# A change to a kernel

A Trainium2 kernel in raw Bass for eight cores. Each change is traced through the code before it is run; then its result is given, and at the end why.

## The inputs

From the reference program:

~~~python
kernel_name = 'mk_seq_postln_d2_jaxref_r8_f47f8d'
~~~

The reference program's inputs, by name, type and shape, before any split over the cores:

~~~text
L0_attn_x: float32 [4, 512, 256]
L0_attn_q_a_w: float32 [256, 192]
L0_attn_q_a_ln_w: float32 [192]
L0_attn_q_b_w: float32 [192, 3072]
L0_attn_kv_a_w: float32 [256, 128]
L0_attn_kv_a_ln_w: float32 [64]
L0_attn_kv_b_w: float32 [64, 4096]
L0_attn_o_w: float32 [2048, 256]
L0_ffn_gate_w: int32 [1024, 256]
L0_ffn_gate_scale: float32 [1024]
L0_ffn_up_w: int32 [1024, 256]
L0_ffn_up_scale: float32 [1024]
L0_ffn_down_w: int32 [256, 1024]
L0_ffn_down_scale: float32 [256]
L1_attn_w_qkv: float32 [256, 768]
L1_attn_w_out: float32 [256, 256]
L1_ffn_up_kernel: float32 [256, 1024]
L1_ffn_up_bias: float32 [1024]
L1_ffn_down_kernel: float32 [1024, 256]
L1_ffn_down_bias: float32 [256]
~~~

## The kernel

This version passes the check below. Parts that the changes do not touch are left out, as marked.

~~~python
from contextlib import ExitStack
import numpy as np
import concourse.bass as bass
from concourse import mybir
F32 = mybir.dt.float32
BF16 = mybir.dt.bfloat16
F32R = mybir.dt.float32r
U32 = mybir.dt.uint32
ALU = mybir.AluOpType
ACT = mybir.ActivationFunctionType
AX = mybir.AxisListType
P = 128
NCORES = 8
B, T, D = 4, 512, 256
SHARE = NCORES // B
TT = T // P
KD = D // P
H = 16
NP = H // 2
LN_EPS, RMS_EPS = 1e-5, 1e-6
NOPE, ROPE, VH, LAT, QL = 128, 64, 128, 64, 192
# ... lines 22 to 26 left out
QOFF = (0, P, 0, 0)
PT_ROW = (TT - 1) * P
# ... lines 29 to 35 left out
GH = H // GROUPS
I = 1024
KI = I // P
ZERO = 128.0
HD = D // H
OWN = P // SHARE
TO = T // SHARE
TOT = TO // P
HALF = T // 2
ROWS = 32
HG = P // ROWS
NG = H // HG
# ... lines 48 to 58 stand in the diff
BUFS = 4
LAG0, LAG1 = 3, 4
# ... lines 61 to 67 stand in the diff
C_SEL, C_SELPAD, C_DEN, C_SIGN, C_HALF = C_BF, C_BF + OWN, C_BF + OWN + 2 * P, C_BF + OWN + 3 * P, C_BF + OWN + 3 * P + 1
C_ALL = C_HALF + 1
V_GATE, V_UP, V_BIAS, V_LNQ, V_ALL = 0, KI, 2 * KI, 3 * KI, 3 * KI + 2
R_DOWN, R_BIAS, R_LNKV, R_ALL = 0, D, 2 * D, 2 * D + LAT
class Chain:
    def __init__(self, engine, sem):
        self.engine, self.sem, self.n = engine, sem, 0
# ... lines 75 to 79 left out
class Norm:
    def __init__(self, sem, stage):
# ... lines 82 to 86 left out
        self.ln_done = sem(stage + "_ln_done")
class Prep:
    def __init__(self, sem):
        self.consts_loaded = sem("consts_loaded")
        self.bf_ready = sem("bf_ready")
        self.warm = sem("warm")
        self.root_chain = sem("root_chain")
# ... lines 94 to 100 stand in the diff
        self.wk_loaded = sem("wk_loaded")
        self.wv_loaded = sem("wv_loaded")
# ... lines 103 to 113 left out
        self.l1w_loaded = sem("l1w_loaded")
# ... lines 115 to 124 left out
        self.fp4_step = [sem(f"fp4_step{m}") for m in range(2)]
        self.fp4_offsets = sem("fp4_offsets")
# ... lines 127 to 150 left out
        self.maxed = sem(stage + "_maxed")
        self.exped = sem(stage + "_exped")
        self.probs_T = sem(stage + "_probs_T")
        self.pT_copied = [sem(stage + f"_pT{i}_copied") for i in range(3)]
        self.pv_done = sem(stage + "_pv_done")
        self.inverted = sem(stage + "_inverted")
# ... lines 157 to 161 left out
        self.scaled = sem(stage + "_scaled")
# ... lines 163 to 171 left out
class Mha(Norm):
    def __init__(self, sem, stage):
        Norm.__init__(self, sem, stage)
        self.proj_out = sem(stage + "_proj_out")
# ... lines 176 to 198 stand in the diff
        self.ctx_kept = sem(stage + "_ctx_kept")
        self.sums_out = sem(stage + "_sums_out")
        self.inverted = sem(stage + "_inverted")
        self.sums_spread = sem(stage + "_sums_spread")
        self.ctx_ready = sem(stage + "_ctx_ready")
def build(nc, w, out):
    ctx = ExitStack()
    with ctx:
        def sb(name, shape, dt=F32):
            return ctx.enter_context(nc.sbuf_tensor(name, shape, dt))
        def sem(name):
# ... lines 210 to 220 stand in the diff
        warm_bf = res[:, 0, :].bitcast(BF16)
        bn6 = sb("bn6", [P, TT, 6])
        mv = sb("mv", [P, TT, 2])
        lnv = sb("lnv", [P, TT])
        rstd = sb("rstd", [P, TT])
        late = sb("late", [P, 2 * KD * I + 2 * KD * NG * P + KD * D + NG * D])
        ident, ident_bf = consts[:, C_IDENT:C_IDENT + P], consts_bf[:, C_IDENT:C_IDENT + P]
        causal_bf = consts_bf[:, C_CAUSAL:C_CAUSAL + P]
        ownrow_bf = consts_bf[:, C_OWNROW:C_OWNROW + 2 * P]
        owncol_bf = consts_bf[:, C_OWNCOL:C_OWNCOL + OWN]
# ... lines 231 to 237 stand in the diff
        lnkv = prows[:, R_LNKV:R_LNKV + LAT]
        eps_ln, eps_rms = eps[:, 0:1], eps[:, 1:2]
        arena = sb("arena", [P, 25988])
        arena_r = sb("arena_r", [P, 14336], F32R)
        def view(memory, at, dims):
            v = memory[:, at:at + int(np.prod(dims))]
            names = "abcd"[:len(dims)]
            if len(dims) == 1:
                return v
            return v.rearrange(f"p ({' '.join(names)}) -> p {' '.join(names)}", **dict(zip(names, dims)))
        class At:
            def __init__(self, memory, at=0):
                self.memory, self.at = memory, at
            def take(self, dims):
                v = view(self.memory, self.at, dims)
                self.at += int(np.prod(dims))
                assert self.at <= self.memory.shape[1], (self.at, dims)
                return v
# ... lines 256 to 262 stand in the diff
        assert H * QL <= 2 * n4 <= H * QL + GH * D
        a, r = At(arena), At(arena_r)
        w_hi, w_lo = r.take([NP, 2, 2, P]), r.take([NP, 2, P])
        qn_hi, qn_lo = r.take([2, T]), r.take([2, T])
        codes_at = r.at
# ... lines 268 to 272 left out
        a.at = pT_at.at
# ... lines 274 to 290 left out
        amax, steps4, floor4, unit4, back4 = (a.take([2, NB]) for _ in range(5))
# ... lines 292 to 295 left out
        q_at = r.at
        gate = f.take([BUFS, HALF])
        h_whole = f.take([BUFS, HALF])
        o = At(arena, fp4_at)
        offsets = [o.take([NB, BS]) for _ in range(2)]
# ... lines 301 to 314 stand in the diff
        ctx1 = f.take([NG, TO])
        ctx1n = f.take([NG, TO])
        inverse_rows = f.take([2, TOT * HG, ROWS])
        newton4 = f.take([4, TT])
        assert f.at <= fp4_at
        def w4_natural(m):
# ... lines 321 to 333 stand in the diff
            return bank[6 + i % 2][:, TO:TO + TOT * HG]
        def inverse_of(i):
            return bank[6 + i % 2][:, TO + TOT * HG:TO + 2 * TOT * HG]
# ... lines 337 to 345 stand in the diff
        m1, f1, m2, f2 = Mla(sem, "mla"), Ffn(sem, "ffn0"), Mha(sem, "mha"), Ffn(sem, "ffn1")
        stored = sem("stored")
        block = ctx.enter_context(nc.Block())
        @block.sync
        def _(sp):
            sp.dma_start(xT[:], w["xT"]).then_inc(g.xT_loaded, 16)
            sp.dma_start(wqa, w["wqa"]).then_inc(g.qa_loaded, 16)
            sp.dma_start(lnkv, w["prows"][:, R_LNKV:R_LNKV + LAT].broadcast_to([P, LAT])).then_inc(g.tables_loaded, 16)
# ... lines 354 to 369 left out
            for i in range(GROUPS):
                of = slice(GH * i, GH * i + GH)
                sp.dma_start(owT[:, of, :], w["owT"][:, of, :]).then_inc(g.ow_loaded[i], 16)
            sp.dma_start(consts[:, C_OWNROW:C_ALL], w["consts"][:, C_OWNROW:C_ALL]).then_inc(g.consts_rest, 16)
            sp.dma_start(prows[:, 0:R_LNKV], w["prows"][:, 0:R_LNKV].broadcast_to([P, R_LNKV])).then_inc(g.prows_loaded, 16)
            sp.dma_start(x_tok[:], w["x_tok"]).then_inc(g.x_loaded, 16)
            sp.wait_ge(g.folded, GROUPS)
            sp.dma_start(fp4[0], w["fp4_up"]).then_inc(g.fp4_loaded[0], 16)
# ... lines 378 to 384 stand in the diff
                sp.dma_start(out[:, t, :], x_tok[:, t, :]).then_inc(stored, 16)
            sp.wait_ge(stored, 16 * TOT)
        @block.gpsimd
# ... lines 388 to 394 stand in the diff
                m, part = divmod(part, CAST_PARTS)
                if part == 0:
                    pool.wait_ge(g.ints_loaded[m], 16)
                of = slice(part * KD * I // CAST_PARTS, (part + 1) * KD * I // CAST_PARTS)
                pool.tensor_scalar(codes[m][:, of], codes[m][:, of].bitcast(F32), -ZERO, None, ALU.add).then_inc(g.ints_cast, 1)
            for n in range(NP):
                for hh in range(2):
                    for q in range(TT):
                        pool.wait_ge(m1.inverted, 3 * (2 * n + hh) + (1, 1, 2, 3)[q])
# ... lines 404 to 406 left out
                    if n == hh == 0:
                        for m, name in enumerate(("gate_codes", "up_codes", "down_codes")):
                            pool.dma_start(codes[m], w[name]).then_inc(g.ints_loaded[m], 16)
# ... lines 410 to 415 stand in the diff
            root = Chain(pool, g.root_chain)
            def newton(z, half, tiles, nth):
                of = slice(half * tiles // 2, (half + 1) * tiles // 2)
# ... lines 419 to 422 left out
                for step in range(ROOT_STEPS):
# ... lines 424 to 428 left out
                    root.did(pool.tensor_scalar(t, t, 1.5, None, ALU.add))
                    root.wait()
                    if step < ROOT_STEPS - 1:
# ... lines 432 to 451 stand in the diff
                pool.tensor_scalar(fp4[m], fp4[m], FP4_MAX / 2, -FP4_MAX / 2, ALU.min, ALU.max).then_inc(g.fp4_step[m], 1)
            def fp4_scale(m):
                pool.wait_ge(g.fp4_step[m], 4)
                blocks = fp4[m].rearrange("p (n k) -> p n k", k=BS)
                pool.tensor_tensor(blocks, blocks, back4[:, m, :].unsqueeze(2).broadcast_to([P, NB, BS]), ALU.mult)\
# ... lines 457 to 465 stand in the diff
            for m in range(2):
                pool.wait_ge(g.fp4_rounded, BACK_PARTS * (m + 1))
                pool.tensor_copy(w4_natural(m), offsets[m].rearrange("p n k -> p (n k)")).then_inc(g.fp4_ready, 1)
        @block.tensor
        def _(pe):
            def transposed(z, source, half, ready):
                for t in (2 * half, 2 * half + 1):
                    pe.wait_ge(ready, t + 1)
                    for k in range(KD):
                        at = k * HALF + t % 2 * P
                        last = pe.transpose(bank[half][:, at:at + P], source[:, t, k * P:(k + 1) * P], ident)
                last.then_inc(z.xs_T, 1)
# ... lines 478 to 632 left out
            def ffn(z, halves, inputs, hidden, ups, downs, lag):
                steps = halves * KI
                for u in range(steps + lag):
# ... lines 636 to 638 left out
                    if u < steps:
# ... lines 640 to 644 left out
                        for m, weights in enumerate(ups):
                            to = bank[2 + u % BUFS][:, m * HALF:(m + 1) * HALF]
# ... lines 647 to 658 left out
                    for t in range(2):
                        for part in range(2):
                            to, first, end = (bank[6 + half], 0, 1) if halves == 2 else (bank[6 + t], t, t)
                            last = pe.matmul(to[:, t * D:(t + 1) * D],
                                             hidden[:, (u - lag) % BUFS, part, t * P:(t + 1) * P], downs[:, i, :],
                                             start=(i == part == 0 and t == first), stop=(i == KI - 1 and part == 1 and t == end))
                        if halves == 1 and i == KI - 1 and t == 0:
                            last.then_inc(z.h_used, 1)
                    last.then_inc(z.h_used, 1)
# ... lines 668 to 750 stand in the diff
                    last = pe.matmul(sums1_of(i)[:, t * HG:(t + 1) * HG], ctx1[:, i, t * P:(t + 1) * P], den_rows[:, ::ROWS],
                                     start=True, stop=True)
                last.then_inc(z.sums_out, 1)
            def spread(i):
                pe.wait_ge(z.inverted, 2 * i + 2)
                for t in range(TOT):
                    last = pe.matmul(spread1_of(i)[:, t * P:(t + 1) * P],
# ... lines 758 to 787 stand in the diff
                    for i in groups:
                        last = pe.matmul(bank[t][:, 0:D], ctx1n[:, i, t * P:(t + 1) * P], wo1[:, i, :],
# ... lines 790 to 798 stand in the diff
            projected((NG - 1,))
            keep_busy(BUSY[0])
            pe.wait_ge(m2.res_done, TOT)
            for t in range(TOT):
                pe.wait_ge(m2.ln_done, t + 1)
# ... lines 804 to 810 left out
        def _(act):
            act.dma_start(params[:], w["params"]).then_inc(g.params_loaded, 16)
            copy = lambda to, src, scale=1.0: act.activation(to, src, ACT.Copy, scale=scale)
            act.preload_act_table_set("natural_log_exp_and_others")
            def inverse_deviation(z, half, tiles, nth):
# ... lines 816 to 819 left out
                act.activation(rstd[:, of], lnv[:, of], ACT.Exp, scale=-0.5).then_inc(z.rstd_ready, 1)
# ... lines 821 to 823 left out
            for t in range(TT):
                act.wait_ge(z.qa_out, t + 1)
# ... lines 826 to 832 stand in the diff
            act.wait_ge(z.rms_log, 2)
            act.activation(rms, lnr, ACT.Exp, scale=-0.5).then_inc(z.rms_ready, 1)
# ... lines 835 to 900 left out
                        nope(n + 1, 1)
# ... lines 902 to 910 stand in the diff
                copy(inputs[0][:, :, half * HALF:(half + 1) * HALF], banked(half)).then_inc(z.xT_hi, 1)
            def high_hidden(z, u, hidden):
# ... lines 913 to 915 left out
                copy(hidden[:, u % BUFS, 0, :], h_whole[:, u % BUFS, :]).then_inc(z.h_hi, 1)
# ... lines 917 to 919 left out
            for u in range(2 * KI + 1):
                if u < 2 * KI:
                    act.wait_ge(z.h_in, u + 1)
                    act.activation(gate[:, u % BUFS, :], bank[2 + u % BUFS][:, 0:HALF], ACT.Silu,
                                   scale=params[:, V_GATE + u % KI:V_GATE + u % KI + 1]).then_inc(z.gated, 1)
# ... lines 925 to 929 left out
            z = m2
# ... lines 931 to 984 stand in the diff
            copy(ctx1[:, NG - 1, :], ctx1_of(NG - 1)).then_inc(z.ctx_kept, 1)
# ... lines 986 to 988 left out
            for t in range(TOT):
                act.wait_ge(z.xs_T, t + 1)
                copy(x_parts1[0][:, :, t * P:(t + 1) * P], bank[t][:, 0:D].rearrange("p (k c) -> p k c", k=KD)).then_inc(z.xT_hi, 1)
            act.preload_act_table_set("gelu_apprx_tanh_and_others")
            for u in range(KI + 1):
                if u < KI:
# ... lines 995 to 997 left out
                    act.activation(h_whole[:, u % BUFS, :], bank[2 + u % BUFS][:, 0:TO], ACT.Gelu_apprx_tanh,
                                   bias=params[:, V_BIAS + u:V_BIAS + u + 1]).then_inc(z.h_whole, 1)
# ... lines 1000 to 1005 left out
        def _(dve):
# ... lines 1007 to 1146 left out
            def fp4_back(part):
                m, part = divmod(part, BACK_PARTS)
                cols = slice(part * KD * I // BACK_PARTS, (part + 1) * KD * I // BACK_PARTS)
                dve.wait_ge(g.fp4_step[m], 5)
                dve.transpose(offsets[m].rearrange("p n k -> p (n k)")[:, cols], fp4[m][:, cols]).then_inc(g.fp4_rounded, 1)
# ... lines 1152 to 1251 left out
            sums(1)
            statistics(z, 1, TT)
# ... lines 1254 to 1317 stand in the diff
                dve.wait_ge(z.proj_out, t + 1)
                dve.tensor_tensor(res[:, t, :], bank[t][:, 0:D], x_own[:, t, :], ALU.add).then_inc(z.res_done, 1)
# ... lines 1320 to 1378 left out
    twice = np.concatenate([q_b, q_b[P:]], axis=0)
# ... lines 1380 to 1393 left out
    for name, at in (("wq1", 0), ("wk1", D)):
        heads = qkv[:, at:at + D].reshape(D, H, 1, HD)
        shared[name] = _tiled(np.concatenate([heads, heads], axis=2).reshape(D, H * ROWS))
    shared["wv1"] = _tiled(qkv[:, 2 * D:])
# ... lines 1398 to 1404 left out
    for core in range(NCORES):
        batch, share = divmod(core, SHARE)
        maps.append(dict(shared, x_tok=np.ascontiguousarray(_tiled(x[batch])), xT=np.ascontiguousarray(_tiled(x[batch].T)),
                         consts=_constants(share)))
# ... lines 1409 to 1416 left out
    for core in range(NCORES):
# ... lines 1418 to 1421 left out
~~~

## The check

Each version is built for the chip and then run in the instruction-level simulator with its race detector on. The run must end, and the outputs must be finite and agree with the reference within bounds. A version can fail by a data race, a semaphore race, a deadlock, NaN or inf, wrong values, a read of memory that it has not written, or a refusal by the build. The simulator fills memory that was never written with NaN and refuses most reads of bytes that still belong to an earlier tile.

## Change 1, to the kernel above

~~~diff
--- before.py
+++ after.py
@@ -48,11 +48,13 @@
 KEYS = tuple(2 * P * (t + 1) for t in range(TOT))
 SPAN = tuple(TO - OWN * j for j in range(TT))
 PT_BUFS = 2 * HG
+PAIRS1 = H // 2
 BS = 32
 AMAX_PARTS = 4
 BACK_PARTS = 4
-OFFSET_PARTS, PAUSE = 4, 2
-BACK_AT = (4, 5, 6, 7, 10, 11, 12, 13)
+OFFSET_PARTS = 4
+EARLY_ROUNDS, ROUND_PARTS = 2, 8
+BACKS = (0, 0, 1, 1, 1, 1, 1, 3)
 NB = 2048 // BS
 ROUND = 1.5 * 2.0 ** 22
 FP4_MAX = 6.0
@@ -61,7 +63,6 @@
 NEG = -3.0e38
 ROOT_GUESS, ROOT_STEPS = 1.835257e-20, 3
 CAST_PARTS = 8
-CLEAR_PARTS = 4
 CAST_FROM = 6
 WARM, BUSY = 10, (9, 2, 5)
 C_IDENT, C_CAUSAL, C_OWNROW, C_OWNCOL, C_BF = 0, P, 2 * P, 4 * P, 4 * P + OWN
@@ -94,7 +95,7 @@
         self.var_safe = sem("var_safe")
         self.guessed = sem("guessed")
         self.cleared = sem("cleared")
-        self.apart_cleared = sem("apart_cleared")
+        self.even_ready = sem("even_ready")
         self.xT_loaded = sem("xT_loaded")
         self.qa_loaded = sem("qa_loaded")
         self.params_loaded = sem("params_loaded")
@@ -176,23 +177,23 @@
         self.xs_T = sem(stage + "_xs_T")
         self.xT_ready = sem(stage + "_xT_ready")
         self.own_T = sem(stage + "_own_T")
+        self.own_T_first = sem(stage + "_own_T_first")
+        self.own_T_second = sem(stage + "_own_T_second")
         self.own_out = sem(stage + "_own_out")
-        self.ownT_d = sem(stage + "_ownT_d")
         self.own_kept = sem(stage + "_own_kept")
         self.q_out = sem(stage + "_q_out")
         self.k_out = sem(stage + "_k_out")
         self.v_out = sem(stage + "_v_out")
         self.q_first = sem(stage + "_q_first")
         self.q_ready = sem(stage + "_q_ready")
-        self.q_apart_d = sem(stage + "_q_apart_d")
-        self.q_apart_a = sem(stage + "_q_apart_a")
         self.k_first = sem(stage + "_k_first")
         self.k_ready = sem(stage + "_k_ready")
         self.v_ready = sem(stage + "_v_ready")
         self.rows_out = sem(stage + "_rows_out")
         self.maxed = sem(stage + "_maxed")
         self.exped = sem(stage + "_exped")
-        self.probs_T = sem(stage + "_probs_T")
+        self.first_T = sem(stage + "_first_T")
+        self.second_T = sem(stage + "_second_T")
         self.pT_first = sem(stage + "_pT_first")
         self.pT_second = sem(stage + "_pT_second")
         self.pv_done = sem(stage + "_pv_done")
@@ -210,11 +211,11 @@
             return ctx.enter_context(nc.semaphore(name))
         consts = sb("consts", [P, C_ALL])
         consts_bf = sb("consts_bf", [P, C_BF], BF16)
-        zeros_bf = sb("zeros_bf", [P, 2 * P], BF16)
         params = sb("params", [P, V_ALL])
         prows = sb("prows", [P, R_ALL])
         eps = sb("eps", [P, 2])
         lnq_s = sb("lnq_s", [P, 2])
+        even_scale = sb("even_scale", [P, 1])
         x_tok = sb("x_tok", [P, TT, D])
         xT = sb("xT", [P, KD, T])
         res = sb("res", [P, TT, D])
@@ -231,7 +232,7 @@
         sel = consts[:, C_SEL:C_SEL + OWN]
         selpad = consts[:, C_SELPAD:C_SELPAD + 2 * P].rearrange("p (a c) -> p a c", a=2)
         den_rows = consts[:, C_DEN:C_DEN + P]
-        sign, half_scale = consts[:, C_SIGN:C_SIGN + 1], consts[:, C_HALF:C_HALF + 1]
+        sign, odd_scale = consts[:, C_SIGN:C_SIGN + 1], consts[:, C_HALF:C_HALF + 1]
         lnq = params[:, V_LNQ:V_LNQ + 2]
         down_scale = prows[:, R_DOWN:R_DOWN + D]
         down_bias = prows[:, R_BIAS:R_BIAS + D]
@@ -256,7 +257,7 @@
         n4 = KD * I
         l = At(late)
         fp4 = [l.take([n4]) for _ in range(2)]
-        wq1, wk1 = l.take([KD, NG * P]), l.take([KD, NG * P])
+        wq1, wk1 = l.take([KD, 2 * P]), l.take([KD, 2 * P])
         wv1, wo1 = l.take([KD, D]), l.take([NG, D])
         l = At(late)
         wqT, owT = l.take([H, QL]), l.take([H, D])
@@ -301,14 +302,12 @@
         r = At(arena_r, codes_at)
         xoT = f.take([KD, TO])
         x_own = f.take([TOT, D])
-        qA = r.take([NG, TO])
-        kA, kB = r.take([NG, T]), r.take([NG, T])
+        q_hi, q_lo = r.take([2, 2, TO]), r.take([2, 2, TO])
+        k_hi, k_lo = r.take([2, T]), r.take([2, T])
         vaug = f.take([TT, H, ROWS])
-        pT1 = [o.take([TT, TO]) for _ in range(PT_BUFS)]
+        pT1 = o.take([PT_BUFS, TT, TO])
         probs1 = [o.take([sum(KEYS)]) for _ in range(2)]
-        nmax1 = f.take([2, TOT])
-        q_apart = view(arena_r, q_at, [H, TO])
-        assert q_at + H * TO <= codes_at
+        nmax1 = f.take([2, TOT, 2])
         r = At(arena_r, q_at)
         x_parts1 = [r.take([KD, TO]) for _ in range(2)]
         h_parts1 = r.take([BUFS, 2, TO])
@@ -321,13 +320,13 @@
             return (w4_up, w4_down)[m].rearrange("p a b -> p (a b)")
         def probs_of(hh, q):
             return probs[hh][:, sum(PROBS[:q]):sum(PROBS[:q + 1])]
-        bank = [ctx.enter_context(nc.psum_tensor(f"bank{i}", [P, 512], F32)) for i in range(8)]
+        banks = ctx.enter_context(nc.psum_tensor("banks", [P, 8, 512], F32))
+        bank = [banks[:, i, :] for i in range(8)]
         qa_bank, lat_bank = (bank[2], bank[5], bank[6], bank[0]), (bank[5], bank[6], bank[0], bank[2])
         qfold_bank, vo_bank = (bank[3], bank[4], bank[7], bank[7]), (bank[7],) * GROUPS
         scores_bank, pT_bank, fold_bank, n_bank, ctx_bank = bank[0:3], bank[3:5], bank[5], bank[6], bank[7]
         out_banks = (bank[6], bank[1])
-        rows_bank = ((bank[0], bank[1]), (bank[3], bank[2]))
-        k_bank, q_bank, v_bank = ((bank[6], bank[4]), (bank[0], bank[7])), (bank[6], bank[4]), (bank[5], bank[6])
+        k_bank, q_bank, v_bank = (bank[6], bank[7]), (bank[3], bank[4]), (bank[5], bank[6])
         def ctx1_of(i):
             return bank[6 + i % 2][:, 0:TO]
         def sums1_of(i):
@@ -337,9 +336,9 @@
         def spread1_of(i):
             return bank[6 + i % 2][:, 0:TO]
         def rows_of(h, t):
-            return rows_bank[h % 2][t][:, 0:KEYS[t]]
-        def pT1_of(h, t):
-            return bank[4 + t][:, 0:KEYS[t]]
+            return banks[:, 2 * t + h % 2, 0:KEYS[t]]
+        def both_rows(t):
+            return banks[:, 2 * t:2 * t + 2, 0:KEYS[t]]
         def probs1_of(h, t):
             return probs1[h % 2][:, sum(KEYS[:t]):sum(KEYS[:t + 1])]
         g = Prep(sem)
@@ -378,7 +377,14 @@
             sp.wait_ge(g.wvo_out, 1)
             sp.dma_start(fp4[1], w["fp4_down"]).then_inc(g.fp4_loaded[1], 16)
             sp.wait_ge(g.wvo_out, GROUPS)
-            for to, name in ((wq1, "wq1"), (wk1, "wk1"), (wv1, "wv1"), (wo1, "wo1")):
+            for to, name in ((wk1, "wk1"), (wq1, "wq1")):
+                once = to.rearrange("p k (i r e d) -> p k i r e d", i=2, r=HG, e=2)
+                twice = w[name].rearrange("p k (i e r c) -> p k i e r c", i=2, e=2, r=HG)
+                for k in range(KD):
+                    for i in range(2):
+                        for e in range(2):
+                            sp.dma_start(once[:, k, i, :, e, :], twice[:, k, i, e, :, 0:HD]).then_inc(g.l1w_loaded, 16)
+            for to, name in ((wv1, "wv1"), (wo1, "wo1")):
                 sp.dma_start(to, w[name]).then_inc(g.l1w_loaded, 16)
             for t in range(TOT):
                 sp.wait_ge(f2.ln_done, t + 1)
@@ -388,7 +394,6 @@
         def _(pool):
             pool.memset(eps[:, 0:1], LN_EPS).then_inc(g.cleared, 1)
             pool.memset(eps[:, 1:2], RMS_EPS).then_inc(g.cleared, 1)
-            pool.memset(zeros_bf[:], 0.0).then_inc(g.cleared, 1)
             pool.wait_ge(g.consts_loaded, 16)
             pool.tensor_copy(consts_bf[:, 0:C_OWNROW], consts[:, 0:C_OWNROW]).then_inc(g.bf_ready, 1)
             def codes_cast(part):
@@ -410,6 +415,7 @@
                     if n == 1 and not hh:
                         pool.wait_ge(g.consts_rest, 16)
                         pool.tensor_copy(consts_bf[:, C_OWNROW:C_BF], consts[:, C_OWNROW:C_BF]).then_inc(g.bf_ready, 1)
+                        pool.tensor_tensor(even_scale[:], sign, odd_scale, ALU.add).then_inc(g.even_ready, 1)
                     for u in range(2 * (2 * n + hh) - CAST_FROM, 2 * (2 * n + hh) - CAST_FROM + 2):
                         if 0 <= u < 3 * CAST_PARTS:
                             codes_cast(u)
@@ -432,20 +438,25 @@
                         root.did(pool.tensor_tensor(y, t, y, ALU.mult))
                     else:
                         pool.tensor_tensor(rstd[:, of], t, y, ALU.mult).then_inc(z.rstd_ready, 1)
-            def fp4_round(m, step):
-                blocks = fp4[m].rearrange("p (n k) -> p n k", k=BS)
-                op, by = ((ALU.add, offsets[m]), (ALU.subtract, offsets[m]),
-                          (ALU.mult, unit4[:, m, :].unsqueeze(2).broadcast_to([P, NB, BS])))[step]
-                if step:
-                    pool.wait_ge(g.fp4_step[m], step)
-                else:
-                    pool.wait_ge(g.fp4_offsets, OFFSET_PARTS * (m + 1))
-                pool.tensor_tensor(blocks, blocks, by, op).then_inc(g.fp4_step[m], 1)
+            def fp4_round(m, step, parts=1):
+                for part in range(parts):
+                    of = slice(part * NB // parts, (part + 1) * NB // parts)
+                    blocks = fp4[m].rearrange("p (n k) -> p n k", k=BS)[:, of, :]
+                    op, by = ((ALU.add, offsets[m][:, of, :]), (ALU.subtract, offsets[m][:, of, :]),
+                              (ALU.mult, unit4[:, m, of].unsqueeze(2).broadcast_to([P, NB // parts, BS])))[step]
+                    if part == 0 and step:
+                        pool.wait_ge(g.fp4_step[m], step)
+                    elif part == 0:
+                        pool.wait_ge(g.fp4_offsets, OFFSET_PARTS * (m + 1))
+                    last = pool.tensor_tensor(blocks, blocks, by, op)
+                last.then_inc(g.fp4_step[m], 1)
             newton(m1, 1, TT, 1)
             pool.wait_ge(m1.ln_done, TT)
             pool.memset(vaug.rearrange("p a b c -> p (a b c)"), 0.0).then_inc(g.cleared, 1)
-            pool.wait_ge(g.cleared, 4)
+            pool.wait_ge(g.cleared, 3)
             pool.memset(vaug[:, :, :, HD:HD + 1], 1.0).then_inc(g.cleared, 1)
+            for step in range(EARLY_ROUNDS):
+                fp4_round(0, step, ROUND_PARTS)
             newton(f1, 0, TT, 2)
             def fp4_clip(m):
                 pool.wait_ge(g.fp4_step[m], 3)
@@ -457,9 +468,7 @@
                     .then_inc(g.fp4_step[m], 1)
             pool.wait_ge(f1.ln_done, TT)
             for m in range(2):
-                for step in range(3):
-                    if m == 0 and step == PAUSE:
-                        pool.wait_ge(m2.q_apart_d, 6)
+                for step in range(0 if m else EARLY_ROUNDS, 3):
                     fp4_round(m, step)
                 fp4_clip(m)
                 fp4_scale(m)
@@ -668,83 +677,87 @@
             pe.wait_ge(g.ints_cast, 3 * CAST_PARTS)
             ffn(f1, 2, x_parts, h_parts, (wg, wu), wd, LAG0)
             z = m2
-            pe.wait_ge(g.l1w_loaded, 64)
+            pe.wait_ge(g.l1w_loaded, 288)
             pe.wait_ge(g.consts_rest, 16)
             pe.wait_ge(g.bf_ready, 2)
-            def keys_out(half, groups):
-                for i in groups:
-                    to = k_bank[half][i // 2][:, (i % 2) * HALF:(i % 2 + 1) * HALF]
+            def keys_out(half):
+                for i in range(2):
                     for k in range(KD):
-                        last = pe.matmul(to, wk1[:, k, i * P:(i + 1) * P], xT[:, k, half * HALF:(half + 1) * HALF],
+                        last = pe.matmul(k_bank[half][:, i * HALF:(i + 1) * HALF], wk1[:, k, i * P:(i + 1) * P],
+                                         xT[:, k, half * HALF:(half + 1) * HALF], start=(k == 0), stop=(k == KD - 1))
+                last.then_inc(z.k_out, 1)
+            def queries_out(t):
+                for i in range(2):
+                    for k in range(KD):
+                        last = pe.matmul(q_bank[t][:, i * P:(i + 1) * P], wq1[:, k, i * P:(i + 1) * P], xoT[:, k, t * P:(t + 1) * P],
                                          start=(k == 0), stop=(k == KD - 1))
-                    if i % 2:
-                        last.then_inc(z.k_out, 1)
+                last.then_inc(z.q_out, 1)
             def values_out(half):
                 for t in (2 * half, 2 * half + 1):
                     for k in range(KD):
                         last = pe.matmul(v_bank[half][:, (t % 2) * D:(t % 2 + 1) * D], xT[:, k, t * P:(t + 1) * P],
                                          wv1[:, k, :], start=(k == 0), stop=(k == KD - 1))
                 last.then_inc(z.v_out, 1)
-            pe.wait_ge(z.xT_ready, 1)
-            pe.wait_ge(f1.scaled, 1)
-            keys_out(0, range(NG))
-            values_out(0)
-            transposed(z, x_tok, 1, f1.ln_done)
-            for k in range(KD):
-                for t in range(TT):
-                    last = pe.matmul(bank[2][:, k * TO + t * OWN:k * TO + (t + 1) * OWN], x_tok[:, t, k * P:(k + 1) * P], sel,
-                                     start=True, stop=True)
-            last.then_inc(z.own_T, 1)
-            pe.wait_ge(z.xT_ready, 2)
-            pe.wait_ge(f1.scaled, 2)
-            keys_out(1, (0, 1))
-            pe.wait_ge(z.ownT_d, 1)
-            for i in range(NG):
-                if i % 2 == 0:
-                    pe.wait_ge(z.k_ready, i // 2 + 1)
-                to = q_bank[i // 2][:, (i % 2) * TO:(i % 2 + 1) * TO]
+            def own_turned(half):
                 for k in range(KD):
-                    last = pe.matmul(to, wq1[:, k, i * P:(i + 1) * P], xoT[:, k, :], start=(k == 0), stop=(k == KD - 1))
-                if i % 2:
-                    last.then_inc(z.q_out, 1)
-            keys_out(1, (2, 3))
-            pe.wait_ge(z.q_ready, 1)
-            values_out(1)
+                    for t in (2 * half, 2 * half + 1):
+                        last = pe.matmul(bank[2][:, k * TO + t * OWN:k * TO + (t + 1) * OWN], x_tok[:, t, k * P:(k + 1) * P], sel,
+                                         start=True, stop=True)
+                last.then_inc(z.own_T, 1)
             def own_rows():
-                pe.wait_ge(z.k_ready, 4)
+                pe.wait_ge(z.k_ready, 2)
                 for t in range(TOT):
-                    for c in range(2):
-                        last = pe.matmul(bank[7][:, t * D:(t + 1) * D], selpad[:, c, :], x_tok[:, 2 * t + c, :],
-                                         start=(c == 0), stop=(c == 1))
+                    for k in range(KD):
+                        last = pe.transpose(bank[7][:, t * D + k * P:t * D + (k + 1) * P], xoT[:, k, t * P:(t + 1) * P], ident)
                 last.then_inc(z.own_out, 1)
-            def rows(h, t):
-                if h >= 2:
-                    pe.wait_ge(z.exped, TOT * (h - 2) + t + 1)
-                to = rows_of(h, t)
-                for keys in (kA, kB):
-                    pe.matmul(to, q_apart[:, h, t * P:(t + 1) * P], keys[:, h // HG, 0:KEYS[t]], start=keys is kA, stop=False)
-                pe.matmul(to[:, KEYS[t] - 2 * P:KEYS[t]], ident_bf, ownrow_bf, start=False, stop=True).then_inc(z.rows_out, 1)
-            def transpose_rows(h, t):
-                pe.wait_ge(z.exped, TOT * h + t + 1)
+            def both_scored(p, t):
+                if p:
+                    pe.wait_ge(z.exped, 4 * (p - 1) + 2 * t + 2)
+                i, e = p // 4, p // 2 % 2
+                pe.wait_ge(z.q_ready, 2 * t + e + 1)
+                pe.wait_ge(z.k_ready, t + 1)
+                for queries, keys in ((q_hi, k_hi), (q_hi, k_lo), (q_lo, k_hi)):
+                    for h in (2 * p, 2 * p + 1):
+                        of = slice(ROWS * (h % HG), ROWS * (h % HG) + ROWS)
+                        pe.matmul(rows_of(h, t), queries[of, e, i, t * P:(t + 1) * P], keys[of, i, 0:KEYS[t]],
+                                  start=(queries is q_hi and keys is k_hi), stop=False)
+                for h in (2 * p, 2 * p + 1):
+                    last = pe.matmul(rows_of(h, t)[:, KEYS[t] - 2 * P:KEYS[t]], ident_bf, ownrow_bf, start=False, stop=True)
+                last.then_inc(z.rows_out, 1)
+            def transpose_first(p):
+                pe.wait_ge(z.exped, 4 * p + 2)
+                pe.wait_ge(z.q_ready, 4)
+                if p:
+                    pe.wait_ge(z.pT_first, p)
+                for x in range(2):
+                    for j in range(2):
+                        at = (2 * x + j) * P
+                        last = pe.transpose(bank[4][:, at:at + P], probs1_of(2 * p + x, 0)[:, j * P:(j + 1) * P], ident)
+                last.then_inc(z.first_T, 1)
+            def transpose_second(h):
+                pe.wait_ge(z.exped, 4 * (h // 2) + 3 + h % 2)
+                pe.wait_ge(z.v_ready, 1)
                 if h:
-                    pe.wait_ge((z.pT_first, z.pT_second)[t], h)
-                for j in range(2 * t + 2):
-                    last = pe.transpose(pT1_of(h, t)[:, j * P:(j + 1) * P], probs1_of(h, t)[:, j * P:(j + 1) * P], ident)
-                last.then_inc(z.probs_T, 1)
-            def weighted(i):
-                pe.wait_ge(z.pT_first, HG * (i + 1))
-                pe.wait_ge(z.pT_second, HG * (i + 1))
-                pe.wait_ge(z.v_ready, 2)
-                if i == 1:
-                    pe.wait_ge(z.own_kept, 1)
-                if i >= 2:
-                    pe.wait_ge(z.ctx_ready, i - 1)
+                    pe.wait_ge(z.pT_second, h)
                 for j in range(TT):
+                    last = pe.transpose(bank[5][:, j * P:(j + 1) * P], probs1_of(h, 1)[:, j * P:(j + 1) * P], ident)
+                last.then_inc(z.second_T, 1)
+            def weighted(i, part):
+                if part == 0:
+                    pe.wait_ge(z.pT_first, 2 * (i + 1))
+                    pe.wait_ge(z.pT_second, HG * (i + 1))
+                    pe.wait_ge(z.v_ready, 2)
+                    if i == 1:
+                        pe.wait_ge(z.own_kept, 1)
+                    if i >= 2:
+                        pe.wait_ge(z.ctx_ready, i - 1)
+                for j in (2 * part, 2 * part + 1):
                     for r in range(HG):
                         h = HG * i + r
                         last = pe.matmul(ctx1_of(i)[ROWS * r:ROWS * r + ROWS, j * OWN:TO], vaug[:, j, h, :],
-                                         pT1[h % PT_BUFS][:, j, j * OWN:TO], start=(j == 0), stop=(j == TT - 1))
-                last.then_inc(z.pv_done, 1)
+                                         pT1[:, h % PT_BUFS, j, j * OWN:TO], start=(j == 0), stop=(j == TT - 1))
+                if part:
+                    last.then_inc(z.pv_done, 1)
             def sums_out(i):
                 pe.wait_ge(z.ctx_kept, i + 1)
                 for t in range(TOT):
@@ -758,30 +771,6 @@
                                      inverse_rows[:, i % 2, t * HG:(t + 1) * HG, :].rearrange("p a b -> p (a b)"), ident,
                                      start=True, stop=True)
                 last.then_inc(z.sums_spread, 1)
-            pe.wait_ge(z.q_apart_d, 3)
-            pe.wait_ge(z.q_apart_a, 1)
-            pe.wait_ge(z.k_ready, 3)
-            pe.wait_ge(z.v_ready, 1)
-            for h in range(2):
-                for t in range(TOT):
-                    rows(h, t)
-            for h in range(H):
-                if h + 2 == H // 2:
-                    pe.wait_ge(z.q_apart_d, 6)
-                    pe.wait_ge(z.q_apart_a, 2)
-                    pe.wait_ge(z.k_ready, 4)
-                for t in range(TOT):
-                    if h + 2 < H:
-                        rows(h + 2, t)
-                    transpose_rows(h, t)
-                if h == 1:
-                    own_rows()
-                if h % HG == 0 and h:
-                    weighted(h // HG - 1)
-                if h % HG == 2 and h > HG:
-                    sums_out(h // HG - 1)
-                if h % HG == 3 and h > HG:
-                    spread(h // HG - 1)
             def projected(groups):
                 pe.wait_ge(z.ctx_ready, groups[-1] + 1)
                 for t in range(TOT):
@@ -790,9 +779,46 @@
                                          start=(i == 0), stop=(i == NG - 1))
                     if i == NG - 1:
                         last.then_inc(z.proj_out, 1)
-            pe.wait_ge(z.exped, TOT * H)
-            projected(range(NG - 2))
-            weighted(NG - 1)
+            own_turned(0)
+            pe.wait_ge(z.xT_ready, 1)
+            pe.wait_ge(f1.scaled, 1)
+            keys_out(0)
+            pe.wait_ge(z.own_T_first, 1)
+            queries_out(0)
+            transposed(z, x_tok, 1, f1.ln_done)
+            own_turned(1)
+            pe.wait_ge(z.xT_ready, 2)
+            both_scored(0, 0)
+            pe.wait_ge(f1.scaled, 2)
+            keys_out(1)
+            pe.wait_ge(z.own_T_second, 1)
+            queries_out(1)
+            values_out(0)
+            both_scored(0, 1)
+            values_out(1)
+            for p in range(PAIRS1):
+                if p + 1 < PAIRS1:
+                    both_scored(p + 1, 0)
+                transpose_first(p)
+                if p == PAIRS1 - 1:
+                    projected(range(NG - 2))
+                if p % 2 == 0 and p > 2:
+                    spread(p // 2 - 2)
+                if p % 2 == 0 and p:
+                    weighted(p // 2 - 1, 0)
+                if p % 2 and p > 1:
+                    sums_out(p // 2 - 1)
+                transpose_second(2 * p)
+                if p + 1 < PAIRS1:
+                    both_scored(p + 1, 1)
+                transpose_second(2 * p + 1)
+                if p % 2 == 0 and p:
+                    weighted(p // 2 - 1, 1)
+                if p == 0:
+                    own_rows()
+            spread(NG - 2)
+            weighted(NG - 1, 0)
+            weighted(NG - 1, 1)
             projected((NG - 2,))
             sums_out(NG - 1)
             spread(NG - 1)
@@ -826,7 +852,7 @@
                 copy(qkv[:, t, :], qa_bank[t][:, 0:QA]).then_inc(z.qa_a, 1)
                 for c, of in enumerate((slice(0, QL), slice(QL, QL + LAT))):
                     act.activation(sq[:, t, of], qa_bank[t][:, of], ACT.Square, accum_out=ssq[:, c, t:t + 1]).then_inc(z.sums_ready, 1)
-            act.wait_ge(g.cleared, 3)
+            act.wait_ge(g.cleared, 2)
             act.wait_ge(z.sums_ready, 2 * TT)
             for c, width in enumerate((QL, LAT)):
                 act.activation(lnr[:, c, :], ssq[:, c, :], ACT.Ln, bias=eps_rms, scale=1.0 / width).then_inc(z.rms_log, 1)
@@ -902,9 +928,6 @@
             copy_probs(NP - 1, 1)
             contexts_kept(NP - 1)
             act.wait_ge(z.n_out, NP)
-            for part in range(CLEAR_PARTS):
-                of = slice(part * H // CLEAR_PARTS, (part + 1) * H // CLEAR_PARTS)
-                copy(q_apart[:, of, :], zeros_bf[:].unsqueeze(1).broadcast_to([P, H // CLEAR_PARTS, TO])).then_inc(g.apart_cleared, 1)
             inverse_deviation(m1, 0, TT, 1)
             def high_inputs(z, half, inputs):
                 act.wait_ge(z.xs_T, half + 1)
@@ -931,54 +954,59 @@
             def inputs_kept(half):
                 act.wait_ge(z.xs_T, half + 1)
                 copy(xT[:, :, half * HALF:(half + 1) * HALF], banked(half)).then_inc(z.xT_ready, 1)
-            def keys_kept(half, banks=range(NG // 2)):
-                for i in banks:
-                    act.wait_ge(z.k_out, 2 * half + i + 1)
-                    copy(kA[:, 2 * i:2 * i + 2, half * HALF:(half + 1) * HALF],
-                         k_bank[half][i][:, :].rearrange("p (a b) -> p a b", a=2)).then_inc(z.k_first, 1)
+            def keys_kept(half):
+                act.wait_ge(z.k_out, half + 1)
+                copy(k_hi[:, :, half * HALF:(half + 1) * HALF], k_bank[half].rearrange("p (a b) -> p a b", a=2)).then_inc(z.k_first, 1)
+            def queries_kept(t):
+                act.wait_ge(z.q_out, t + 1)
+                for e, scale in enumerate((even_scale[:], odd_scale)):
+                    act.activation(q_hi[:, e, :, t * P:(t + 1) * P], q_bank[t][:, 0:2 * P].rearrange("p (a b) -> p a b", a=2),
+                                   ACT.Copy, scale=scale).then_inc(z.q_first, 1)
             def values_kept(half):
                 act.wait_ge(z.v_out, half + 1)
-                act.wait_ge(g.cleared, 5)
+                act.wait_ge(g.cleared, 4)
                 copy(vaug[:, 2 * half:2 * half + 2, :, 0:HD],
-                     v_bank[half][:, :].rearrange("p (t h d) -> p t h d", t=2, h=H)).then_inc(z.v_ready, 1)
+                     v_bank[half].rearrange("p (t h d) -> p t h d", t=2, h=H)).then_inc(z.v_ready, 1)
+            def exps1(h, t):
+                act.wait_ge(z.maxed, TOT * (h // 2) + t + 1)
+                if h >= 2 and t == 0:
+                    act.wait_ge(z.first_T, h // 2)
+                if h >= 2 and t == 1:
+                    act.wait_ge(z.second_T, h - 1)
+                act.activation(probs1_of(h, t), rows_of(h, t), ACT.Exp, bias=nmax1[:, h // 2 % 2, t, h % 2:h % 2 + 1]).then_inc(z.exped, 1)
+            def copy_second(h):
+                act.wait_ge(z.second_T, h + 1)
+                if h >= PT_BUFS:
+                    act.wait_ge(z.pv_done, (h - PT_BUFS) // HG + 1)
+                copy(pT1[:, h % PT_BUFS, :, P:2 * P], bank[5].rearrange("p (j c) -> p j c", j=TT)).then_inc(z.pT_second, 1)
             act.wait_ge(g.consts_rest, 16)
+            act.wait_ge(g.even_ready, 1)
             inputs_kept(0)
+            act.wait_ge(z.own_T, 1)
+            copy(xoT[:, :, 0:P], bank[2].rearrange("p (a b) -> p a b", a=KD)[:, :, 0:P]).then_inc(z.own_T_first, 1)
             inverse_deviation(f1, 1, TT, 1)
             keys_kept(0)
+            queries_kept(0)
+            inputs_kept(1)
+            for h in range(2):
+                exps1(h, 0)
+            keys_kept(1)
+            queries_kept(1)
             values_kept(0)
-            inputs_kept(1)
-            keys_kept(1, (0,))
-            for i in range(NG // 2):
-                act.wait_ge(z.q_out, i + 1)
-                act.activation(qA[:, 2 * i:2 * i + 2, :], q_bank[i][:, :].rearrange("p (a b) -> p a b", a=2), ACT.Copy,
-                               scale=sign).then_inc(z.q_first, 1)
-            def last_apart(i):
-                act.wait_ge(z.q_ready, i + 1)
-                of, groups = slice(ROWS * (HG - 1), P), slice(2 * i, 2 * i + 2)
-                copy(q_apart.rearrange("p (i r) t -> p i r t", r=HG)[of, groups, HG - 1, :], qA[of, groups, :].bitcast(F32))\
-                    .then_inc(z.q_apart_a, 1)
-            act.wait_ge(g.apart_cleared, CLEAR_PARTS)
-            last_apart(0)
-            keys_kept(1, (1,))
-            last_apart(1)
+            for h in range(2):
+                exps1(h, 1)
             values_kept(1)
-            def exps1(h, t):
-                act.wait_ge(z.maxed, TOT * h + t + 1)
-                if h >= 2:
-                    act.wait_ge(z.probs_T, TOT * (h - 2) + t + 1)
-                act.activation(probs1_of(h, t), rows_of(h, t), ACT.Exp, bias=nmax1[:, h % 2, t:t + 1]).then_inc(z.exped, 1)
-            for t in range(TOT):
-                exps1(0, t)
-            for h in range(H):
-                for t in range(TOT):
-                    if h + 1 < H:
-                        exps1(h + 1, t)
-                act.wait_ge(z.probs_T, TOT * h + 2)
-                if h >= PT_BUFS:
-                    act.wait_ge(z.pv_done, (h - PT_BUFS) // HG + 1)
-                copy(pT1[h % PT_BUFS][:, :, P:2 * P], pT1_of(h, 1).rearrange("p (j c) -> p j c", j=TT)).then_inc(z.pT_second, 1)
-                if h % HG == 1 and h > HG:
-                    i = h // HG - 1
+            for p in range(PAIRS1):
+                if p + 1 < PAIRS1:
+                    for h in (2 * p + 2, 2 * p + 3):
+                        exps1(h, 0)
+                for h in (2 * p, 2 * p + 1):
+                    copy_second(h)
+                if p + 1 < PAIRS1:
+                    for h in (2 * p + 2, 2 * p + 3):
+                        exps1(h, 1)
+                if p % 2 == 0 and p:
+                    i = p // 2 - 1
                     act.wait_ge(z.pv_done, i + 1)
                     copy(ctx1[:, i, :], ctx1_of(i)).then_inc(z.ctx_kept, 1)
             act.wait_ge(z.pv_done, NG)
@@ -1254,64 +1282,63 @@
             normalise(z, 1, TT, x_tok)
             z = m2
             dve.wait_ge(g.consts_rest, 16)
-            def low_keys(half, banks):
-                for i in banks:
-                    dve.wait_ge(z.k_first, 2 * half + i + 1)
-                    of = (slice(None), slice(2 * i, 2 * i + 2), slice(half * HALF, (half + 1) * HALF))
-                    dve.tensor_tensor(kB[of], k_bank[half][i][:, :].rearrange("p (a b) -> p a b", a=2), kA[of].bitcast(F32),
-                                      ALU.subtract).then_inc(z.k_ready, 1)
-            low_keys(0, (0, 1))
-            dve.wait_ge(z.own_T, 1)
-            copy(xoT.rearrange("p a b -> p (a b)"), bank[2][:, :]).then_inc(z.ownT_d, 1)
-            low_keys(1, (0,))
-            for i in range(NG // 2):
-                groups = slice(2 * i, 2 * i + 2)
-                dve.wait_ge(z.q_first, i + 1)
-                dve.scalar_tensor_tensor(qA[:, groups, :], q_bank[i][:, :].rearrange("p (a b) -> p a b", a=2),
-                                         half_scale, qA[:, groups, :].bitcast(F32), ALU.mult, ALU.add)\
-                    .then_inc(z.q_ready, 1)
-                dve.wait_ge(z.q_ready, i + 1)
-                dve.wait_ge(g.apart_cleared, CLEAR_PARTS)
-                for r in range(HG - 1):
-                    of = slice(ROWS * r, ROWS * r + ROWS)
-                    copy(q_apart.rearrange("p (i r) t -> p i r t", r=HG)[of, groups, r, :], qA[of, groups, :].bitcast(F32))\
-                        .then_inc(z.q_apart_d, 1)
-            low_keys(1, (1,))
-            def maxima1(h, t):
-                dve.wait_ge(z.rows_out, TOT * h + t + 1)
-                dve.tensor_reduce(nmax1[:, h % 2, t:t + 1], rows_of(h, t), AX.X, ALU.max, negate=True).then_inc(z.maxed, 1)
-            def copy_first(h):
-                dve.wait_ge(z.probs_T, TOT * h + 1)
+            def low_keys(half):
+                dve.wait_ge(z.k_first, half + 1)
+                of = (slice(None), slice(None), slice(half * HALF, (half + 1) * HALF))
+                dve.tensor_tensor(k_lo[of], k_bank[half].rearrange("p (a b) -> p a b", a=2), k_hi[of].bitcast(F32),
+                                  ALU.subtract).then_inc(z.k_ready, 1)
+            def low_queries(t):
+                for e, scale in enumerate((even_scale[:], odd_scale)):
+                    dve.wait_ge(z.q_first, 2 * t + e + 1)
+                    of = (slice(None), e, slice(None), slice(t * P, (t + 1) * P))
+                    dve.scalar_tensor_tensor(q_lo[of], q_bank[t][:, 0:2 * P].rearrange("p (a b) -> p a b", a=2), scale,
+                                             q_hi[of].bitcast(F32), ALU.mult, ALU.subtract).then_inc(z.q_ready, 1)
+            def maxima1(p, t):
+                dve.wait_ge(z.rows_out, TOT * p + t + 1)
+                dve.tensor_reduce(nmax1[:, p % 2, t, :], both_rows(t), AX.X, ALU.max, negate=True).then_inc(z.maxed, 1)
+            def copy_first(p):
+                dve.wait_ge(z.first_T, p + 1)
+                h = 2 * p
                 if h >= PT_BUFS:
                     dve.wait_ge(z.pv_done, (h - PT_BUFS) // HG + 1)
-                copy(pT1[h % PT_BUFS][:, 0:2, 0:P], pT1_of(h, 0).rearrange("p (j c) -> p j c", j=2)).then_inc(z.pT_first, 1)
+                copy(pT1[:, h % PT_BUFS:h % PT_BUFS + 2, 0:2, 0:P],
+                     bank[4].rearrange("p (x j c) -> p x j c", x=2, j=2)).then_inc(z.pT_first, 1)
             def inverses1(i):
                 dve.wait_ge(z.sums_out, i + 1)
                 dve.reciprocal(inverse_of(i), sums1_of(i)).then_inc(z.inverted, 1)
                 dve.wait_ge(z.inverted, 2 * i + 1)
-                copy(inverse_rows[:, i % 2, :, :], inverse_of(i).unsqueeze(2).broadcast_to([P, TOT * HG, ROWS]))                    .then_inc(z.inverted, 1)
+                copy(inverse_rows[:, i % 2, :, :], inverse_of(i).unsqueeze(2).broadcast_to([P, TOT * HG, ROWS]))\
+                    .then_inc(z.inverted, 1)
             def contexts1(i):
                 dve.wait_ge(z.sums_spread, i + 1)
                 dve.tensor_tensor(ctx1n[:, i, :], ctx1[:, i, :], spread1_of(i), ALU.mult).then_inc(z.ctx_ready, 1)
-            for h in range(2):
-                for t in range(TOT):
-                    maxima1(h, t)
-            for h in range(H):
-                if h + 2 < H:
-                    maxima1(h + 2, 0)
-                copy_first(h)
-                if h + 2 < H:
-                    maxima1(h + 2, 1)
-                if h == 1:
+            low_keys(0)
+            low_queries(0)
+            dve.wait_ge(z.own_T, 2)
+            copy(xoT[:, :, P:2 * P], bank[2].rearrange("p (a b) -> p a b", a=KD)[:, :, P:2 * P]).then_inc(z.own_T_second, 1)
+            maxima1(0, 0)
+            low_keys(1)
+            low_queries(1)
+            maxima1(0, 1)
+            backs = 0
+            for p in range(PAIRS1):
+                if p + 1 < PAIRS1:
+                    maxima1(p + 1, 0)
+                copy_first(p)
+                if p + 1 < PAIRS1:
+                    maxima1(p + 1, 1)
+                if p == 0:
                     dve.wait_ge(z.own_out, 1)
-                    copy(x_own.rearrange("p a b -> p (a b)"), bank[7][:, :]).then_inc(z.own_kept, 1)
-                if h % HG == 3 and h > HG:
-                    inverses1(h // HG - 1)
-                if h % HG == 0 and h > HG:
-                    contexts1(h // HG - 2)
-                if h in BACK_AT:
-                    fp4_back(BACK_AT.index(h))
-            contexts1(NG - 2)
+                    copy(x_own.rearrange("p a b -> p (a b)"), bank[7]).then_inc(z.own_kept, 1)
+                if p % 2 and p > 1:
+                    inverses1(p // 2 - 1)
+                if p % 2 == 0 and p > 2:
+                    contexts1(p // 2 - 2)
+                if p == PAIRS1 - 1:
+                    contexts1(NG - 2)
+                for _ in range(BACKS[p]):
+                    fp4_back(backs)
+                    backs += 1
             inverses1(NG - 1)
             contexts1(NG - 1)
             for t in range(TOT):
~~~

### Trace

1. Hunks in order.
   - Constants: `PAIRS1`, `EARLY_ROUNDS`, `ROUND_PARTS` and `BACKS` arrive; `PAUSE`, `BACK_AT` and `CLEAR_PARTS` go.
   - Semaphores: `even_ready`, `own_T_first`, `own_T_second`, `first_T`, `second_T` replace the apart, `ownT_d` and `probs_T` ones.
   - Buffers: `zeros_bf` and `q_apart` go. `even_scale` arrives, `wq1`/`wk1` shrink to two groups, `q_hi/q_lo/k_hi/k_lo` replace `qA/kA/kB`, `pT1` becomes one view, and `nmax1` grows from 4 to 8 words.
   - PSUM: one tensor `banks`. Rows use banks 0-3, `k_bank` 6/7, `q_bank` 3/4, `v_bank` 5/6, transposes 4/5.
   - SP: 16 weight pieces plus 2 loads.
   - Pool: `cleared` loses one count, `even_scale` is made, and two rounding steps move earlier.
   - PE, ACT, DVE: attention goes by head pairs.

2. Weights. Each of `wk1`, `wq1` makes 2·2·2 = 8 DMAs; 16 + 2 = 18, and 18·16 = 288, matching `pe.wait_ge(g.l1w_loaded, 288)`. The source head is i·8 + e·4 + r, and its destination column is i·128 + r·32 + e·16 + d. For p=5, h=10: i=1, e=0, r=2, which is what `i, e = p // 4, p // 2 % 2` and `h % HG` select. The new ends in `late` are 5120 for both, 5632 for `wv1` and 6656 for `wo1`, lower than before, after the unchanged `wvo_out` wait.

3. Are both scales sound? `even_scale` is `sign + odd_scale`. The old formula `sign*q`, rounded, plus `half_scale*q` gave a high part and a residue, so the scales mask one 16-row half each if the constants are s/-s and 0/s. `_constants` is left out; the names and the old arithmetic agree. Pool writes `even_scale` after `consts_rest`; ACT waits on `even_ready`, and DVE inherits that through `q_first`.

4. `cleared` gives eps 1, 2, vaug zero 3, ones 4. The waits are 2, 3 and 4, so the counts agree. `BACKS` sums to 8 = 2·`BACK_PARTS`.

5. First use of bank 2: `own_turned(0)` has no wait of its own. The FFN's last use of bank 2 is u=12, and downs through u=15 need hidden values made from it. The x_tok halves 0 and 1 need the half-0 transpose, issued in left-out PE lines; ACT's `xs_T` wait shows it exists. ACT copies columns 0:128, and `own_T_first` is waited before `own_turned(1)` writes the bank again. `own_T_second` precedes `both_scored(0, 1)`.

6. Prologue banks. `keys_out(0)` in bank 6 waits for `f1.scaled` 1, and `keys_out(1)` in bank 7 for 2. `both_scored(0,0)` uses banks 0/1 after `xT_ready` 2. `both_scored(0,1)` uses banks 2/3 after `q_ready` 3, so both `low_queries(0)` reads of bank 3 are over. `transpose_first` takes bank 4 after `q_ready` 4, `transpose_second` bank 5 after `v_ready` 1, and `values_out(1)` bank 6 after `k_ready` 1. These close.

7. Can the prologue deadlock? DVE waits for `own_T` 2 before `maxima1(0,0)`; PE issues `own_turned(1)` before `both_scored(0,0)`. ACT's `exps1(0,0)` needs `maxed` 1, which needs only that. `keys_kept(1)` follows and PE reaches `keys_out(1)` without needing `exped`. No cycle appears.

8. Main loop counts. `exped` for pair p is 4p+1, 4p+2 at t=0 and 4p+3, 4p+4 at t=1. p=0: `both_scored(1,0)` waits for 2, `transpose_first(0)` for 2, seconds for 3 and 4. p=4: `copy_first(4)` has h=8 and waits for `pv_done` 1, from PE's p=2. p=7: `transpose_first` waits for 30, so `projected(range(2))` may reuse banks 0/1. `weighted(3,0)` waits for `pT_first` 8, `pT_second` 16, `ctx_ready` 2. The chain `sums_out(2)`, `inverses1(2)`, `spread(2)`, `contexts1(2)` advances.

9. Do the row tiles collide? Heads 0 and 1 use rows 0 and 32 but banks 2t and 2t+1. The next pair, rows 64 and 96, is separated by `exped`. The Trainium skill, on TensorE, names starts 0/32/64/96 and requires different row tiles to keep off one bank at the same time; this holds. The split group of `weighted` has no other writer in its bank between its parts.

10. Pool's early rounds need `fp4_offsets` 4 before `newton(f1, 0, ...)`. The producer lines are left out, so its order against that root is not shown. Parts are disjoint and use the same lanes. `nmax1` adds four words under `assert f.at <= fp4_at`, whose `fp4_at` is left out.

11. Are the reads of the query bank ordered between ACT and DVE? ACT runs, for e = 0 and 1, `act.activation(q_hi[:, e, ...], q_bank[t][:, 0:2 * P]..., scale=scale).then_inc(z.q_first, 1)`. Both read bank 3 at t=0. DVE runs `dve.wait_ge(z.q_first, 2 * t + e + 1)` and then `scalar_tensor_tensor` on `q_bank[t]`. At t=0, e=0 the wait is 1, met by ACT's first activation. ACT's second activation, reading the same bank on the same 128 partitions, waits for nothing from DVE, and DVE's read for e = 0 waits for nothing from it. At t=1 the wait is 3, with bank 4 in the same position. The key path differs: one ACT read per bank, then DVE.

12. Does read against read count? The Trainium skill's PSUM page states that ScalarE-read with VectorE-read on one bank × quadrant raises `PSUM_COLLISION`, and that it is to be guarded by semaphore. DVE may be delayed by `low_keys`, but that is timing, not order. The old code gave each bank one ACT read before its DVE read, so this overlap is new.

13. Weighing: arithmetic, counts and bank reuse close. The early rounds and four words rest on lines left out. The fault shown is step 11: two engines reading bank 3, then bank 4, unordered. It depends on the check holding reads against reads, as the chip does. The forecast is a PSUM bank conflict.

Verdict before the run: it fails with a data race (chance of passing: 40 in 100).

### Result

The version failed with a data race.

~~~text
PsumBankConflict: PSUM bank conflict (core 0): DVE READ(banks) and the earlier Activation READ(banks) both use PSUM bank 3, partitions 0-31, and nothing orders them: the earlier instruction is Activation instruction #199 and engine DVE is only synchronized with Activation instructions through #198.
Prior Instruction I-2523 : ACT Activation out=[dt.float32r@arena_r_set+8704:[[14336, 128], [256, 2], [1, 128]]] in=[dt.float32@banks_set+1536:[[4096, 128], [1, 256]], 0, dt.float32@consts_set+1025:[[1026, 128], [1, 1]], 0] func=ActivationFunctionType.Copy  update:S[mha_q_first]++1
Current Instruction I-3397 : DVE TensorScalarPtr wait:S[mha_q_first]>=1 out=[dt.float32r@arena_r_set+9216:[[14336, 128], [256, 2], [1, 128]]] in=[dt.float32@banks_set+1536:[[4096, 128], [1, 256]], dt.float32@even_scale_set:[[1, 128], [1, 1]], dt.float32@arena_r_set+8192:[[14336, 128], [256, 2], [1, 128]]] op0=AluOpType.mult reverse0=False op1=AluOpType.subtract reverse1=False apply_transpose=False is_tensor_scalar_addr=False is_scalar_tensor_tensor=True is_tensor_tensor_scan=False negate_second_output=False  update:S[mha_q_ready]++1
~~~

## Trying a fix

Step 11 found it. Activation instruction #199 is the second read in `queries_kept(0)`; I-3397, the first DVE read in `low_queries(0)`, waits only for `mha_q_first` 1, so it is ordered through #198. Both counts are needed before bank 3, then bank 4.

~~~diff
--- before.py
+++ after.py
@@ -1290,5 +1290,5 @@
             def low_queries(t):
                 for e, scale in enumerate((even_scale[:], odd_scale)):
-                    dve.wait_ge(z.q_first, 2 * t + e + 1)
+                    dve.wait_ge(z.q_first, 2 * t + 2)
                     of = (slice(None), e, slice(None), slice(t * P, (t + 1) * P))
                     dve.scalar_tensor_tensor(q_lo[of], q_bank[t][:, 0:2 * P].rearrange("p (a b) -> p a b", a=2), scale,
~~~

DVE now waits for `q_first` 2 before reading bank 3 and 4 before bank 4, so both ACT reads of each bank precede both DVE reads. ACT's second activation needs nothing from DVE, so no cycle is added, and later users of these banks wait on `q_ready`. No count or space changes. What remains is a hidden second fault: the early Pool rounds and the left-out constants are not shown. Chance of passing: 82 in 100.

The patched version passed the check.

The pass confirms that waiting for both counts orders the two engines on banks 3 and 4; the patched version was not run on a chip. The patch cures the fault. The wait for e = 1 keeps its old value, and the wait for e = 0 rises to it. That gives up only DVE's even-half read beside ACT's odd-half activation on the same bank, the overlap at fault. The left-out lines named in the forecast are unchanged, and the version with them passed.

## Why change 1 failed

The rule is in the Trainium skill's PSUM page: two engines on one bank and quadrant need an order between them, reads against reads included. Before the change, ACT read each query bank in one activation with one count, so DVE's wait for that count covered every ACT read of the bank.

On a chip, overlapping reads would do harm: the page measured colliding readers as mostly getting wrong data.

The trace in hindsight. The forecast before the first run was right. Steps 11 and 12 decided it, and the message settles step 13's doubt whether the check holds reads against reads.

Step 5 holds on bank 2: with 16 steps and `BUFS` 4, `bank[2 + u % BUFS]` is bank 2 at u = 0, 4, 8 and 12, so 12 is the FFN's last use. Its words "x_tok halves 0 and 1" are false: `own_turned(0)` reads tiles 0 and 1, which together are half 0, and half 1 has its own transpose before `own_turned(1)`.

Step 3 rested on left-out `_constants`, step 5 on left-out PE lines, and step 10 on the left-out producer of `fp4_offsets` and on `fp4_at`. The patched version, which leaves those places alone, passed in the simulator.

To carry over. When one engine's single read of a PSUM bank is split into several instructions with a count each, check that each of them is ordered, before or after, against every access of another engine to the same bank and quadrant, even if both only read. Where the other engine comes after all of the reads, its first access has to be ordered after the last of them, for instance by a wait for the last count.
